# Two graph-attention layers with layer norm, adjacency bias and residual

A Trainium2 kernel in raw Bass, and a series of changes to it. Each change is traced through the code, then its result is given.

Each `layer_pass` handles 16 graphs, and each graph has 48 steps, one per pair of head and 128-row tile. The tensor engine makes scores in `s_ps`, the vector engine adds the bias and finds the row extreme, the scalar engine takes the exponential, and the tensor engine transposes the result and weighs the values into `o_ps`. Between these, `side_tasks` schedules projections, transposes and next-graph preparation on the two banks of `m_ps`, with `bank_free` waiting for the previous user of a bank. Most float32 matmul operands are split into a high and a low `F32R` part, and SP DMAs carry loads, stores and the copies into `qk_stack`. Cross-engine order comes from semaphores, most of whose targets `Graph.count`, `slot_count` and `group_count` compute, for the peeled graphs as well as for the loop over graphs 1 to 14.

## The inputs

The reference program's inputs, by name, type and shape:

~~~text
x: float32 [16, 512, 384]
adj: float32 [16, 512, 512]
L0_gnn_Wq: float32 [384, 384]
L0_gnn_bq: float32 [384]
L0_gnn_Wk: float32 [384, 384]
L0_gnn_bk: float32 [384]
L0_gnn_Wv: float32 [384, 384]
L0_gnn_bv: float32 [384]
L0_gnn_beta: float32 []
L1_gnn_Wq: float32 [384, 384]
L1_gnn_Wk: float32 [384, 384]
L1_gnn_Wv: float32 [384, 384]
L1_gnn_bv: float32 [384]
L1_gnn_Wo: float32 [384, 384]
L1_gnn_bo: float32 [384]
~~~

## The kernel

This version passes the check below.

~~~python
from contextlib import ExitStack
import concourse.bass as bass
from concourse import mybir
import numpy as np
F32 = mybir.dt.float32
F32R = mybir.dt.float32r
ALU = mybir.AluOpType
ACT = mybir.ActivationFunctionType
AX = mybir.AxisListType
B, N, D, H = 16, 512, 384, 12
HD = D // H
P = 128
T = N // P
C = D // P
GH = P // HD
G = H // GH
STEPS = H * T
PAIRS = H // 2
EPS = 1e-5
MASKED = -9000000000000000.0
BIG = 3.0e38
SPLIT_ROWS = 3 * HD
STACKS = 3
BIAS_STEPS = (5, 19, 27, 35)
LAG_TURN = 2
LAG_LO = 3
LAG_TOTAL = T + 2
LAG_WEIGH = ((8, 8, 9, 10), (7, 8, 9, 10))
LAG_COPY, LAG_OUT, LAG_NORM = T + 7, T + 8, T + 9
class Graph:
    def __init__(self, c, i=None):
        self.c, self.i = c, i
    def next(self):
        return Graph(self.c + 1, self.i)
    def prev(self):
        return Graph(self.c - 1, self.i)
    def exists(self):
        return self.i is not None or 0 <= self.c < B
    def slot(self):
        return self.c % 2
    def number(self):
        return self.c if self.i is None else self.i * 2 + self.c
    def count(self, per_graph, more):
        c = self.c * per_graph + more
        assert self.i is None or c > 0, "a wait on zero"
        return c if self.i is None else self.i * (2 * per_graph) + c
    def slot_count(self, by):
        c = by * (self.c // 2 + 1)
        return c if self.i is None else self.i * by + c
    def group_slot(self, g):
        return (G * self.c + g) % 2
    def group_count(self, g, by, back=0):
        c = by * ((G * self.c + g - back) // 2 + 1)
        return c if self.i is None else self.i * (G * by) + c
def wait(eng, sem, value):
    if not isinstance(value, int) or value > 0:
        eng.wait_ge(sem, value)
def side_tasks(layer):
    tasks = []
    def add(kind, k, off, start, parts=1):
        tasks.append((tuple(range(start, start + parts)), kind, k, off))
    for p in range(PAIRS):
        step = 2 * T * p + T + LAG_OUT
        add("turn_out", p, -(step // STEPS), step % STEPS)
    for t in range(T):
        add("value", t, 0, 3 + t)
    add("qk", 2, 0, 0, 3)
    add("qk", 3, 0, 7, 3)
    if layer == 0:
        add("qk", 4, 0, 16, 4)
        add("qk", 5, 0, 20, 5)
        for t in range(T):
            add("turn_h", t, 1, (25, 27, 28, 30)[t])
        add("qk", 0, 1, 31, 5)
        add("qk", 1, 1, 36, 5)
    else:
        for t in range(T):
            add("turn_a", t, -1, 11 + t)
        add("qk", 4, 0, 16, 4)
        add("qk", 5, 0, 20, 3)
        add("project", 0, -1, 23, 3)
        add("turn_h", 0, 1, 26)
        add("turn_h", 1, 1, 27)
        add("project", 1, -1, 28, 3)
        add("turn_h", 2, 1, 31)
        add("turn_h", 3, 1, 33)
        add("project", 2, -1, 34, 3)
        add("project", 3, -1, 36, 3)
        add("qk", 0, 1, 39, 3)
        add("qk", 1, 1, 41, 3)
    tasks.sort()
    end, placed = [-2, -1], []
    for steps, kind, k, off in tasks:
        bank = end.index(min(end))
        assert steps[0] > end[bank]
        end[bank] = steps[-1]
        placed.append((steps, kind, k, off, bank))
    return placed
def layer_pass(nc, layer, x_in, adj, w_in, b_in, beta, x_out):
    first = layer == 0
    side = side_tasks(layer)
    stats_steps = (10, 11, 13, 14) if first else (10, 18, 19, 21)
    moments_step = stats_steps[-1] + 1
    tail = max(LAG_NORM, *(steps[-1] + 2 for steps, _, _, off, _ in side if off < 0)) + 1
    names = ["q", "k", "v"] + ([] if first else ["o"])
    scale = {n: 1.0 for n in names}
    scale["q"] = float(np.float32(HD ** -0.5)) if first else float(np.float32(D ** -0.5)) / 2
    negate = -1.0 if first else -2.0
    ctx = ExitStack()
    with ctx:
        def sb(name, shape, dt=F32):
            return ctx.enter_context(nc.sbuf_tensor(f"{name}_{layer}", shape, dt))
        def psum(name, shape):
            return ctx.enter_context(nc.psum_tensor(f"{name}_{layer}", shape, F32))
        def sem(name):
            return ctx.enter_context(nc.semaphore(f"{name}_{layer}"))
        x_next = sb("x_next", [P, T, D])
        x_sb = sb("x", [P, T, D])
        bias = sb("bias", [P, 2, T, N])
        w_hi = {n: sb(f"w{n}_hi", [P, C, D], F32R) for n in names}
        w_lo = {n: sb(f"w{n}_lo", [P, C, D], F32R) for n in names}
        h = sb("h", [P, 2, D])
        ht_hi, ht_lo = (sb(f"ht_{s}", [P, C, N], F32R) for s in ("hi", "lo"))
        qk_parts = sb("qk_parts", [P, 4, N], F32R)
        qk_stack = sb("qk_stack", [SPLIT_ROWS, 2, 2, GH, N], F32R)
        v_stack = sb("v_stack", [P, T, PAIRS, 3, 2 * HD], F32R)
        masked = sb("masked", [P, 4, N])
        probs = sb("probs", [P, 4, N])
        pt_hi, pt_lo = (sb(f"pt_{s}", [P, 2, T, N], F32R) for s in ("hi", "lo"))
        out_t = sb("out_t", [P, N])
        neg_max = sb("neg_max", [P, 2, H, T])
        sums = sb("sums", [P, 2, H, T])
        rsum = sb("rsum", [P, 2, 2, T])
        stat = sb("stat", [P, T, 6])
        mean_var = sb("mean_var", [P, T, 2])
        var_eps, root0, sq, half_var, prod, fix, rstd, neg_mean, shift = (
            sb(n, [P, T]) for n in ("var_eps", "root0", "sq", "half_var", "prod", "fix", "rstd", "neg_mean", "shift"))
        eps, neg_half, one_half = (sb(n, [P, T]) for n in ("eps", "neg_half", "one_half"))
        ident = sb("ident", [P, P])
        fold = sb("fold", [P, 2 * HD])
        one_rows = sb("one_rows", [P, P], F32R)
        row_raw = sb("row_raw", [1, D])
        v_row = sb("v_row", [P, D], F32R)
        if first:
            qk_bias = sb("qk_bias", [P, 2, G])
            beta_col = sb("beta_col", [P, 1])
            scaled, hole = sb("scaled", [P, N]), sb("hole", [P, N])
            update = sb("update", [P, 2, T, 2 * HD])
        else:
            o_row = sb("o_row", [P, D], F32R)
            attn = sb("attn", [P, T, D])
            at_hi, at_lo = (sb(f"at_{s}", [P, T, C, P], F32R) for s in ("hi", "lo"))
            halves = sb("halves", [P, 2, T, N // 2])
            total = sb("total", [P, 2, H, T])
            size = sb("size", [P, 2, T])
            kept = sb("kept", [P, 2, 2, T])
        w_raw = {n: b[:].rearrange("p t n -> p (t n)")[:, 0:C * D].rearrange("p (c n) -> p c n", c=C)
                 for n, b in zip(names, (masked, probs, x_sb) if first else (masked, probs, x_sb, attn))}
        s_ps, t_ps, m_ps = (psum(n, [P, b, N]) for n, b in (("s_ps", 2), ("t_ps", 3), ("m_ps", 2)))
        o_ps = psum("o_ps", [P, N])
        w_loaded = {n: sem(f"w{n}_loaded") for n in names}
        w_upper, w_split = sem("w_upper"), sem("w_split")
        consts, consts_in = sem("consts"), sem("consts_in")
        next_loaded, x_loaded, x_stored = ([sem(f"{n}{t}") for t in range(T)]
                                           for n in ("next_loaded", "x_loaded", "x_stored"))
        adj_loaded = [sem(f"adj_loaded{s}") for s in range(2)]
        stacked = [[sem(f"stacked{s}{j}") for j in range(GH)] for s in range(2)]
        scores_done, masked_done, probs_done, turned = (
            sem(n) for n in ("scores_done", "masked_done", "probs_done", "turned"))
        hi_done, lo_done, weighed = (sem(n) for n in ("hi_done", "lo_done", "weighed"))
        out_copied, rsum_done = sem("out_copied"), sem("rsum_done")
        stat_done, mv_done, ln_steps, h_done = (sem(n) for n in ("stat_done", "mv_done", "ln_steps", "h_done"))
        made = {k: sem(f"{k}_made") for k in ("turn_h", "qk", "value", "turn_a", "project", "turn_out")}
        upper = {k: sem(f"{k}_upper") for k in ("turn_h", "qk", "value", "turn_a")}
        taken = {k: sem(f"{k}_taken") for k in ("turn_h", "qk", "value", "turn_a", "project", "turn_out")}
        per = {"turn_h": T, "qk": 2 * G, "value": T, "turn_a": T, "project": T, "turn_out": PAIRS}
        if first:
            bias_steps, bias_done, updated = sem("bias_steps"), sem("bias_done"), sem("updated")
        else:
            halved, folded, total_done, size_done, kept_done = (
                sem(n) for n in ("halved", "folded", "total_done", "size_done", "kept_done"))
        LN_STEPS = 9
        place = {(kind, k): n for n, (_, kind, k, _, _) in enumerate(side)}
        def bank_of(kind, k):
            return side[place[kind, k]][4]
        def bank_free(eng, kind, k, graph):
            job = graph.c - side[place[kind, k]][3]
            at = place[kind, k] - 1
            while at >= -2 * len(side):
                _, kind0, k0, off, bank = side[at % len(side)]
                before = Graph(job + off + at // len(side), graph.i)
                if bank == bank_of(kind, k) and before.exists():
                    wait(eng, taken[kind0], before.count(per[kind0], k0 + 1))
                    return
                at -= 1
        def tasks_at(step, graph, which):
            if step < 0:
                step, graph = step + STEPS, graph.prev()
            for steps, kind, k, off, _ in side:
                of = Graph(graph.c + off, graph.i)
                if of.exists() and (step in steps if which is None else step == steps[which]):
                    yield kind, k, of, steps
        def tile_of(step, graph, lag):
            n, g = step - lag, graph
            while n < 0:
                n, g = n + STEPS, g.prev()
            return (g, n) if n < STEPS and g.exists() else None
        def pair_of(step, graph, lag):
            at = tile_of(step, graph, lag)
            if at and at[1] % (2 * T) == T:
                return at[0], at[1] // (2 * T)
            return None
        def walk(eng, head, job):
            head(Graph(0))
            job(Graph(0), range(STEPS))
            with eng.Fori(0, (B - 2) // 2) as i:
                job(Graph(1, i), range(STEPS))
                job(Graph(2, i), range(STEPS))
            job(Graph(B - 1), range(STEPS))
            job(Graph(B), range(tail))
        block = ctx.enter_context(nc.Block())
        @block.sync
        def _(sp):
            def load_adj(g):
                wait(sp, masked_done, g.prev().count(STEPS, 0))
                sp.dma_start(bias[:, g.slot()], adj[g.number()].rearrange("(t p) n -> p t n", p=P)
                             ).then_inc(adj_loaded[g.slot()], 16)
            def load_next(g, t):
                wait(sp, h_done, g.prev().count(T, t + 1))
                sp.dma_start(x_next[:, t], x_in[g.number(), t * P:(t + 1) * P, :]).then_inc(next_loaded[t], 16)
            def load_x(g):
                for t in range(T):
                    wait(sp, x_stored[t], g.count(16, 0))
                    sp.dma_start(x_sb[:, t], x_in[g.number(), t * P:(t + 1) * P, :]).then_inc(x_loaded[t], 16)
            def store_x(g):
                for t in range(T):
                    if first:
                        wait(sp, updated, g.count(PAIRS, PAIRS))
                    else:
                        wait(sp, taken["project"], g.count(T, t + 1))
                    sp.dma_start(x_out[g.number(), t * P:(t + 1) * P, :], x_sb[:, t]).then_inc(x_stored[t], 16)
            def stack(g, grp):
                slot = g.group_slot(grp)
                wait(sp, taken["qk"], g.count(2 * G, 2 * grp + 2))
                for j in range(GH):
                    for r, pick in enumerate((slice(0, 3, 2), slice(0, 4, 3), slice(1, 3))):
                        sp.dma_start(qk_stack[r * HD:(r + 1) * HD, slot, :, j, :].bitcast(F32),
                                     qk_parts[j * HD:(j + 1) * HD, pick, :].bitcast(F32)
                                     ).then_inc(stacked[slot][j], 16)
            for t in range(T):
                load_next(Graph(0), t)
            for n, name in enumerate(names):
                sp.dma_start(w_raw[name], w_in[name].rearrange("(c p) n -> p c n", p=P)).then_inc(w_loaded[name], 16)
                if n == 0:
                    sp.dma_start(row_raw[:], b_in["v"].unsqueeze(0)).then_inc(consts_in, 16)
                    if first:
                        sp.dma_start(qk_bias[:, 0, :], b_in["q"].rearrange("(g p) -> p g", p=P),
                                     allow_slow_non_contiguous=True).then_inc(consts_in, 16)
                        sp.dma_start(qk_bias[:, 1, :], b_in["k"].rearrange("(g p) -> p g", p=P),
                                     allow_slow_non_contiguous=True).then_inc(consts_in, 16)
                        sp.dma_start(beta_col[:], beta.partition_broadcast(P)).then_inc(consts_in, 16)
            sp.dma_start(bias[:, 0], adj[0].rearrange("(t p) n -> p t n", p=P)).then_inc(adj_loaded[0], 16)
            if not first:
                sp.wait_ge(w_split, len(names) + 1)
                sp.dma_start(row_raw[:], b_in["o"].unsqueeze(0)).then_inc(consts_in, 16)
            def job(g, steps):
                if g.next().exists():
                    load_adj(g.next())
                    for t in range(T):
                        load_next(g.next(), t)
                if first and g.prev().exists():
                    store_x(g.prev())
                if g.exists():
                    stack(g, 1)
                    if first:
                        load_x(g)
                    stack(g, 2)
                if not first and g.prev().exists():
                    store_x(g.prev())
                if g.next().exists():
                    stack(g.next(), 0)
                if not first and g.exists():
                    load_x(g)
            walk(sp, lambda g: stack(g, 0), job)
            for t in range(T):
                sp.wait_ge(x_stored[t], 16 * B)
        @block.gpsimd
        def _(pool):
            nc.gpsimd.memset(ident[:], 0.0)
            nc.gpsimd.memset(fold[:], 0.0)
            nc.gpsimd.memset(one_rows[:].bitcast(F32), 0.0)
            nc.gpsimd.memset(v_row[:].bitcast(F32), 0.0)
            if not first:
                nc.gpsimd.memset(o_row[:].bitcast(F32), 0.0)
            nc.gpsimd.memset(eps[:], EPS)
            nc.gpsimd.memset(neg_half[:], -0.5)
            nc.gpsimd.memset(one_half[:], 1.5)
            nc.gpsimd.memset(v_stack[:].bitcast(F32), 0.0).then_inc(consts, 1)
            pool.wait_ge(consts, 1)
            nc.gpsimd.memset(one_rows[0:1, :].bitcast(F32), 1.0).then_inc(consts, 1)
            pool.wait_ge(consts, 2)
            nc.gpsimd.memset(one_rows[HD:HD + 1, :].bitcast(F32), 1.0).then_inc(consts, 1)
            pool.wait_ge(consts, 3)
            nc.gpsimd.affine_select(out=ident[:], in_=ident[:], compare_op=ALU.not_equal, fill=1.0, base=0,
                                    pattern=[[-1, P]], channel_multiplier=1).then_inc(consts, 1)
            for r in range(2):
                view = fold[:].rearrange("p (b c) -> p b c", b=2)
                nc.gpsimd.affine_select(out=view, in_=view, compare_op=ALU.not_equal, fill=1.0, base=-HD * r,
                                        pattern=[[-2 * HD, 2], [-1, HD]], channel_multiplier=1
                                        ).then_inc(consts, 1)
                pool.wait_ge(consts, 5 + r)
            def inverse_deviation(g):
                pool.wait_ge(mv_done, g.count(1, 1))
                wait(pool, h_done, g.count(T, 0))
                nc.gpsimd.tensor_tensor(var_eps[:], mean_var[:, :, 1], eps[:], ALU.add).then_inc(ln_steps, 1)
                pool.wait_ge(ln_steps, g.count(LN_STEPS, 1))
                nc.gpsimd.tensor_tensor(root0[:], var_eps[:], neg_half[:], ALU.pow).then_inc(ln_steps, 1)
                pool.wait_ge(ln_steps, g.count(LN_STEPS, 2))
                nc.gpsimd.tensor_tensor(sq[:], root0[:], root0[:], ALU.mult).then_inc(ln_steps, 1)
                nc.gpsimd.tensor_tensor(half_var[:], var_eps[:], neg_half[:], ALU.mult).then_inc(ln_steps, 1)
                nc.gpsimd.tensor_scalar(neg_mean[:], mean_var[:, :, 0], -1.0, None, ALU.mult).then_inc(ln_steps, 1)
                pool.wait_ge(ln_steps, g.count(LN_STEPS, 5))
                nc.gpsimd.tensor_tensor(prod[:], sq[:], half_var[:], ALU.mult).then_inc(ln_steps, 1)
                pool.wait_ge(ln_steps, g.count(LN_STEPS, 6))
                nc.gpsimd.tensor_tensor(fix[:], prod[:], one_half[:], ALU.add).then_inc(ln_steps, 1)
                pool.wait_ge(ln_steps, g.count(LN_STEPS, 7))
                nc.gpsimd.tensor_tensor(rstd[:], root0[:], fix[:], ALU.mult).then_inc(ln_steps, 1)
                pool.wait_ge(ln_steps, g.count(LN_STEPS, 8))
                nc.gpsimd.tensor_tensor(shift[:], neg_mean[:], rstd[:], ALU.mult).then_inc(ln_steps, 1)
            def make_bias(g, t):
                tile = bias[:, g.slot(), t, :]
                if t == 0:
                    pool.wait_ge(adj_loaded[g.slot()], g.slot_count(16))
                wait(pool, bias_done, g.count(T, t))
                nc.gpsimd.tensor_tensor(scaled[:], tile, beta_col[:].broadcast_to([P, N]), ALU.mult
                                        ).then_inc(bias_steps, 1)
                nc.gpsimd.tensor_scalar(hole[:], tile, 0.0, MASKED, ALU.is_le, ALU.mult).then_inc(bias_steps, 1)
                pool.wait_ge(bias_steps, g.count(2 * T, 2 * t + 2))
                nc.gpsimd.tensor_tensor(tile, scaled[:], hole[:], ALU.add).then_inc(bias_done, 1)
            def update_x(g, p):
                pool.wait_ge(taken["turn_out"], g.count(PAIRS, p + 1))
                if p == 0:
                    for t in range(T):
                        pool.wait_ge(x_loaded[t], g.count(16, 16))
                cols = x_sb[:, :, p * 2 * HD:(p + 1) * 2 * HD]
                nc.gpsimd.tensor_tensor(cols, cols, update[:, p % 2], ALU.add).then_inc(updated, 1)
            def total_of(g, n):
                u, t = n // T, n % T
                pool.wait_ge(masked_done, g.count(STEPS, n + 1))
                if t == 0:
                    wait(pool, total_done, g.count(H, u - 1))
                nc.gpsimd.tensor_tensor(halves[:, u % 2, t, :], masked[:, n % 4, 0:N // 2],
                                        masked[:, n % 4, N // 2:N], ALU.add).then_inc(halved, 1)
                if t == T - 1:
                    pool.wait_ge(halved, g.count(STEPS, n + 1))
                    for level, w in enumerate((N // 4, N // 8, N // 16)):
                        nc.gpsimd.tensor_tensor(halves[:, u % 2, :, 0:w], halves[:, u % 2, :, 0:w],
                                                halves[:, u % 2, :, w:2 * w], ALU.add).then_inc(folded, 1)
                        pool.wait_ge(folded, g.count(3 * H, 3 * u + level + 1))
            def head(g):
                if first:
                    pool.wait_ge(consts_in, 16 * 4)
                    for t in range(T):
                        make_bias(g, t)
                inverse_deviation(g)
            def job(g, steps):
                for step in steps:
                    if not first and g.exists():
                        total_of(g, step)
                    if first and g.next().exists() and step in BIAS_STEPS:
                        make_bias(g.next(), BIAS_STEPS.index(step))
                    if step == moments_step + 1 and g.exists() and g.next().exists():
                        inverse_deviation(g.next())
                    at = pair_of(step, g, LAG_NORM)
                    if first and at:
                        update_x(*at)
            walk(pool, head, job)
        @block.scalar
        def _(act):
            def apply_norm(g, t):
                if t == 0:
                    act.wait_ge(ln_steps, g.count(LN_STEPS, LN_STEPS))
                wait(act, made["turn_h"], g.count(T, max(t - 1, 0)))
                nc.scalar.activation(h[:, t % 2, :], x_next[:, t, :], ACT.Relu, bias=shift[:, t:t + 1],
                                     scale=rstd[:, t:t + 1]).then_inc(h_done, 1)
            def upper_part(kind, k, g, bank):
                act.wait_ge(made[kind], g.count(per[kind], k + 1))
                if kind == "turn_h":
                    nc.scalar.activation(ht_hi[:, :, k * P:(k + 1) * P],
                                         m_ps[:, bank, 0:D].rearrange("p (c n) -> p c n", c=C),
                                         ACT.Copy).then_inc(upper[kind], 1)
                elif kind == "turn_a":
                    nc.scalar.activation(at_hi[:, k], m_ps[:, bank, 0:D].rearrange("p (c n) -> p c n", c=C),
                                         ACT.Copy).then_inc(upper[kind], 1)
                elif kind == "value":
                    nc.scalar.activation(v_stack[:, k, :, 0:3:2, 0:HD],
                                         m_ps[:, bank, 0:D].rearrange("p (a b d) -> p a b d", b=2, d=HD),
                                         ACT.Copy).then_inc(upper[kind], 1)
                elif kind == "qk":
                    grp, which = k // 2, k % 2
                    if which == 0 and not (g.i is None and g.c == 0 and grp == 0):
                        for j in range(GH):
                            act.wait_ge(stacked[1 - g.group_slot(grp)][j], g.group_count(grp, 16 * STACKS, 1))
                    if first:
                        nc.scalar.activation(qk_parts[:, 2 * which, :], m_ps[:, bank, :], ACT.Identity,
                                             bias=qk_bias[:, which, grp:grp + 1]).then_inc(upper[kind], 1)
                    else:
                        nc.scalar.activation(qk_parts[:, 2 * which, :], m_ps[:, bank, :], ACT.Copy).then_inc(upper[kind], 1)
            for name in names:
                act.wait_ge(w_loaded[name], 16)
                nc.scalar.activation(w_hi[name][:], w_raw[name], ACT.Copy, scale=scale[name]).then_inc(w_upper, 1)
            act.wait_ge(consts_in, 16 * (4 if first else 1))
            act.wait_ge(consts, 1)
            nc.scalar.activation(v_row[0:1, :], row_raw[:], ACT.Copy).then_inc(w_upper, 1)
            if not first:
                act.wait_ge(consts_in, 32)
                nc.scalar.activation(o_row[0:1, :], row_raw[:], ACT.Copy).then_inc(w_upper, 1)
            def head(g):
                for t in range(T):
                    apply_norm(g, t)
                    upper_part("turn_h", t, g, bank_of("turn_h", t))
                for k in range(2):
                    upper_part("qk", k, g, bank_of("qk", k))
            def job(g, steps):
                for step in steps:
                    for kind, k, of, _ in tasks_at(step - 1, g, -1):
                        if kind in upper:
                            upper_part(kind, k, of, bank_of(kind, k))
                    for kind, k, of, _ in tasks_at(step + 1, g, 0):
                        if kind == "turn_h":
                            apply_norm(of, k)
                    at = pair_of(step, g, LAG_COPY)
                    if at:
                        act.wait_ge(weighed, at[0].count(STEPS, (2 * at[1] + 2) * T))
                        wait(act, made["turn_out"], at[0].count(PAIRS, at[1]))
                        nc.scalar.activation(out_t[:], o_ps[:], ACT.Copy).then_inc(out_copied, 1)
                    at = tile_of(step, g, LAG_TURN)
                    if at:
                        of, n = at
                        u, t = n // T, n % T
                        act.wait_ge(turned, of.count(STEPS, n + 1))
                        if t == 0:
                            wait(act, weighed, of.count(STEPS, (u - 1) * T))
                        nc.scalar.activation(pt_hi[:, u % 2, :, t * P:(t + 1) * P],
                                             t_ps[:, n % 3, :].rearrange("p (c q) -> p c q", c=T),
                                             ACT.Copy).then_inc(hi_done, 1)
                    if g.exists():
                        n = step
                        u, t = n // T, n % T
                        act.wait_ge(masked_done, g.count(STEPS, n + 1))
                        wait(act, turned, g.count(STEPS, n - 3))
                        if n == 0 and g.prev().exists():
                            act.wait_ge(rsum_done, g.prev().count(PAIRS, 1))
                        nc.scalar.activation(probs[:, n % 4, :], masked[:, n % 4, :], ACT.Exp,
                                             bias=neg_max[:, g.slot(), u, t:t + 1], scale=-1.0,
                                             accum_out=sums[:, g.slot(), u, t:t + 1]).then_inc(probs_done, 1)
            walk(act, head, job)
        @block.vector
        def _(dve):
            def lower_part(kind, k, g, bank):
                if kind == "project":
                    dve.wait_ge(made[kind], g.count(T, k + 1))
                    dve.wait_ge(x_loaded[k], g.count(16, 16))
                    row = x_sb[:, k, :]
                    nc.vector.tensor_tensor(row, m_ps[:, bank, 0:D], row, ALU.add).then_inc(taken[kind], 1)
                    return
                dve.wait_ge(upper[kind], g.count(per[kind], k + 1))
                if kind == "turn_h":
                    cols = slice(k * P, (k + 1) * P)
                    nc.vector.tensor_tensor(ht_lo[:, :, cols], m_ps[:, bank, 0:D].rearrange("p (c n) -> p c n", c=C),
                                            ht_hi[:, :, cols].bitcast(F32), ALU.subtract).then_inc(taken[kind], 1)
                elif kind == "turn_a":
                    nc.vector.tensor_tensor(at_lo[:, k], m_ps[:, bank, 0:D].rearrange("p (c n) -> p c n", c=C),
                                            at_hi[:, k].bitcast(F32), ALU.subtract).then_inc(taken[kind], 1)
                elif kind == "value":
                    nc.vector.tensor_tensor(v_stack[:, k, :, 0:3:2, HD:2 * HD],
                                            m_ps[:, bank, 0:D].rearrange("p (a b d) -> p a b d", b=2, d=HD),
                                            v_stack[:, k, :, 0:3:2, 0:HD].bitcast(F32), ALU.subtract
                                            ).then_inc(taken[kind], 1)
                elif kind == "qk":
                    grp, which = k // 2, k % 2
                    if first:
                        nc.vector.scalar_tensor_tensor(out=qk_parts[:, 2 * which + 1, :], in0=m_ps[:, bank, :],
                                                       scalar=qk_bias[:, which, grp:grp + 1],
                                                       in1=qk_parts[:, 2 * which, :].bitcast(F32), op0=ALU.add,
                                                       op1=ALU.subtract).then_inc(taken[kind], 1)
                    else:
                        nc.vector.tensor_tensor(qk_parts[:, 2 * which + 1, :], m_ps[:, bank, :],
                                                qk_parts[:, 2 * which, :].bitcast(F32), ALU.subtract
                                                ).then_inc(taken[kind], 1)
            def statistics(g, t):
                dve.wait_ge(next_loaded[t], g.count(16, 16))
                nc.vector.bn_stats(stat[:, t, :], x_next[:, t, :]).then_inc(stat_done, 1)
            def moments_wait(g):
                dve.wait_ge(stat_done, g.count(T, T))
                wait(dve, ln_steps, g.count(LN_STEPS, 0))
            def moments():
                for t in range(T):
                    last = nc.vector.bn_aggr(mean_var[:, t, :], stat[:, t, :])
                last.then_inc(mv_done, 1)
            for n, name in enumerate(names):
                dve.wait_ge(w_upper, n + 1)
                nc.vector.scalar_tensor_tensor(out=w_lo[name][:].rearrange("p c n -> p (c n)"),
                                               in0=w_raw[name].rearrange("p c n -> p (c n)"), scalar=scale[name],
                                               in1=w_hi[name][:].rearrange("p c n -> p (c n)").bitcast(F32),
                                               op0=ALU.mult, op1=ALU.subtract).then_inc(w_split, 1)
            if first:
                nc.vector.tensor_scalar(qk_bias[:, 0, :], qk_bias[:, 0, :], scale["q"], None, ALU.mult
                                        ).then_inc(w_split, 1)
            dve.wait_ge(w_upper, len(names) + 1)
            nc.vector.tensor_tensor(v_row[HD:HD + 1, :], row_raw[:], v_row[0:1, :].bitcast(F32), ALU.subtract
                                    ).then_inc(w_split, 1)
            if not first:
                dve.wait_ge(w_upper, len(names) + 2)
                nc.vector.tensor_tensor(o_row[HD:HD + 1, :], row_raw[:], o_row[0:1, :].bitcast(F32),
                                        ALU.subtract).then_inc(w_split, 1)
            def head(g):
                for t in range(T):
                    statistics(g, t)
                moments_wait(g)
                moments()
                for t in range(T):
                    lower_part("turn_h", t, g, bank_of("turn_h", t))
                for k in range(2):
                    lower_part("qk", k, g, bank_of("qk", k))
                if first:
                    dve.wait_ge(bias_done, T)
                else:
                    dve.wait_ge(adj_loaded[0], 16)
            def out_rows(g, p, stage):
                sl = g.slot()
                mine = slice(2 * p, 2 * p + 2)
                if stage == 0:
                    dve.wait_ge(probs_done, g.count(STEPS, (2 * p + 2) * T))
                    wait(dve, taken["turn_out"], g.count(PAIRS, p - 1))
                    nc.vector.reciprocal(rsum[:, p % 2], sums[:, sl, mine, :]).then_inc(rsum_done, 1)
                    if not first:
                        dve.wait_ge(total_done, g.count(H, 2 * p + 2))
                        wait(dve, kept_done, g.count(PAIRS, p))
                        nc.vector.scalar_tensor_tensor(
                            out=size[:].rearrange("p h t -> p (h t)"),
                            in0=neg_max[:, sl, mine, :].rearrange("p h t -> p (h t)"), scalar=0.0,
                            in1=total[:, sl, mine, :].rearrange("p h t -> p (h t)"), op0=ALU.not_equal, op1=ALU.max
                        ).then_inc(size_done, 1)
                elif stage == 1 and not first:
                    dve.wait_ge(size_done, g.count(PAIRS, p + 1))
                    dve.wait_ge(rsum_done, g.count(PAIRS, p + 1))
                    nc.vector.scalar_tensor_tensor(
                        out=kept[:, p % 2].rearrange("p h t -> p (h t)"), in0=size[:].rearrange("p h t -> p (h t)"),
                        scalar=0.0, in1=rsum[:, p % 2].rearrange("p h t -> p (h t)"), op0=ALU.is_gt, op1=ALU.mult
                    ).then_inc(kept_done, 1)
                elif stage == 2:
                    dve.wait_ge(made["turn_out"], g.count(PAIRS, p + 1))
                    factor = rsum if first else kept
                    if first:
                        dve.wait_ge(rsum_done, g.count(PAIRS, p + 1))
                        wait(dve, updated, g.count(PAIRS, p - 1))
                        out = update[:, p % 2].rearrange("p t (h d) -> p t h d", h=2)
                    else:
                        dve.wait_ge(kept_done, g.count(PAIRS, p + 1))
                        if p == 0:
                            wait(dve, made["turn_a"], g.count(T, 0))
                        out = attn[:, :, p * 2 * HD:(p + 1) * 2 * HD].rearrange("p t (h d) -> p t h d", h=2)
                    by = factor[:, p % 2].rearrange("p h t -> p t h").unsqueeze(3).broadcast_to([P, T, 2, HD])
                    nc.vector.tensor_tensor(out, m_ps[:, bank_of("turn_out", p), 0:N // 2].rearrange("p (t h d) -> p t h d", t=T, h=2), by,
                                            ALU.mult).then_inc(taken["turn_out"], 1)
            def job(g, steps):
                for step in steps:
                    for kind, k, of, _ in tasks_at(step - 2, g, -1):
                        if kind != "turn_out":
                            lower_part(kind, k, of, bank_of(kind, k))
                    if g.exists() and g.next().exists():
                        if step in stats_steps:
                            statistics(g.next(), stats_steps.index(step))
                        if step == moments_step:
                            moments_wait(g.next())
                    for stage, lag in enumerate((LAG_COPY, LAG_OUT, LAG_NORM)):
                        at = pair_of(step, g, lag)
                        if at:
                            out_rows(*at, stage)
                    if not first:
                        at = tile_of(step, g, LAG_TOTAL)
                        if at and at[1] % T == 0:
                            of, u = at[0], at[1] // T
                            dve.wait_ge(folded, of.count(3 * H, 3 * u + 3))
                            nc.vector.tensor_reduce(total[:, of.slot(), u, :], halves[:, u % 2, :, 0:N // 16], AX.X,
                                                    ALU.add).then_inc(total_done, 1)
                    if g.exists():
                        n = step
                        dve.wait_ge(scores_done, g.count(STEPS, n + 1))
                        if n == 0 and not (g.i is None and g.c == 0):
                            if first:
                                dve.wait_ge(bias_done, g.count(T, T))
                            else:
                                dve.wait_ge(adj_loaded[g.slot()], g.slot_count(16))
                        wait(dve, probs_done, g.count(STEPS, n - 3))
                        if not first:
                            wait(dve, halved, g.count(STEPS, n - 3))
                    at = tile_of(step, g, LAG_LO)
                    if at:
                        of, n = at
                        u, t = n // T, n % T
                        dve.wait_ge(hi_done, of.count(STEPS, n + 1))
                        dst = (slice(None), u % 2, slice(None), slice(t * P, (t + 1) * P))
                        nc.vector.tensor_tensor(pt_lo[dst], t_ps[:, n % 3, :].rearrange("p (c q) -> p c q", c=T),
                                                pt_hi[dst].bitcast(F32), ALU.subtract).then_inc(lo_done, 1)
                    if g.exists():
                        n = step
                        u, t = n // T, n % T
                        nc.vector.tensor_tensor_reduce(
                            out=masked[:, n % 4, :], in0=s_ps[:, n % 2, :], in1=bias[:, g.slot(), t, :], scale=negate,
                            scalar=BIG, op0=ALU.add, op1=ALU.min, accum_out=neg_max[:, g.slot(), u, t:t + 1]
                        ).then_inc(masked_done, 1)
                        if step == moments_step and g.next().exists():
                            moments()
            walk(dve, head, job)
        @block.tensor
        def _(pe):
            def three_passes(out, a_hi, a_lo, b_hi, b_lo, row, part, parts):
                terms = [(a[c], b[c]) for c in range(C) for a, b in ((a_hi, b_hi), (a_hi, b_lo), (a_lo, b_hi))]
                if row is not None:
                    terms.append((one_rows[:], row[:]))
                for n in range(len(terms) * part // parts, len(terms) * (part + 1) // parts):
                    last = nc.tensor.matmul(out, *terms[n], start=n == 0, stop=n == len(terms) - 1)
                return last
            def make(kind, k, g, part=0, parts=1):
                out = m_ps[:, bank_of(kind, k), :]
                if part == 0:
                    bank_free(pe, kind, k, g)
                if kind == "turn_h":
                    pe.wait_ge(h_done, g.count(T, k + 1))
                    for c in range(C):
                        last = nc.tensor.transpose(out[:, c * P:(c + 1) * P], h[:, k % 2, c * P:(c + 1) * P], ident[:])
                elif kind == "turn_a":
                    pe.wait_ge(taken["turn_out"], g.count(PAIRS, PAIRS))
                    for c in range(C):
                        last = nc.tensor.transpose(out[:, c * P:(c + 1) * P], attn[:, k, c * P:(c + 1) * P], ident[:])
                elif kind == "project":
                    if part == 0:
                        pe.wait_ge(taken["turn_a"], g.count(T, k + 1))
                    last = three_passes(out[:, 0:D], *([x[:, k, c, :] for c in range(C)] for x in (at_hi, at_lo)),
                                        *([w["o"][:, c, :] for c in range(C)] for w in (w_hi, w_lo)), o_row, part, parts)
                elif kind == "value":
                    pe.wait_ge(taken["turn_h"], g.count(T, T))
                    rows = slice(k * P, (k + 1) * P)
                    last = three_passes(out[:, 0:D], *([x[:, c, rows] for c in range(C)] for x in (ht_hi, ht_lo)),
                                        *([w["v"][:, c, :] for c in range(C)] for w in (w_hi, w_lo)), v_row, part, parts)
                elif kind == "qk":
                    if part == 0:
                        pe.wait_ge(taken["turn_h"], g.count(T, T))
                    name, cols = "qk"[k % 2], slice(k // 2 * P, (k // 2 + 1) * P)
                    last = three_passes(out, *([w[name][:, c, cols] for c in range(C)] for w in (w_hi, w_lo)),
                                        *([x[:, c, :] for c in range(C)] for x in (ht_hi, ht_lo)), None, part, parts)
                elif kind == "turn_out":
                    pe.wait_ge(out_copied, g.count(PAIRS, k + 1))
                    for t in range(T):
                        last = nc.tensor.matmul(out[:, t * 2 * HD:(t + 1) * 2 * HD], out_t[:, t * P:(t + 1) * P],
                                                fold[:], start=True, stop=True)
                if part == parts - 1:
                    last.then_inc(made[kind], 1)
            def weigh(g, u, c):
                if c == 0:
                    pe.wait_ge(lo_done, g.count(STEPS, (u + 1) * T))
                    if u % 2 == 0:
                        wait(pe, out_copied, g.count(PAIRS, u // 2))
                if u == 0:
                    pe.wait_ge(taken["value"], g.count(T, c + 1))
                values = v_stack[:, c, u // 2].rearrange("p a b -> p (a b)")
                values = values[:, 0:P] if u % 2 == 0 else values[:, 2 * HD:2 * HD + P]
                nc.tensor.matmul(o_ps[:], values, pt_hi[:, u % 2, c, :], start=u % 2 == 0 and c == 0, stop=False)
                nc.tensor.matmul(o_ps[:], values, pt_lo[:, u % 2, c, :], start=False,
                                 stop=u % 2 == 1 and c == T - 1).then_inc(weighed, 1)
            pe.wait_ge(consts, 6)
            pe.wait_ge(w_split, len(names) + 2)
            def head(g):
                for t in range(T):
                    make("turn_h", t, g)
                for k in range(2):
                    make("qk", k, g)
            def job(g, steps):
                for step in steps:
                    if g.exists():
                        n = step
                        u, t = n // T, n % T
                        grp, j = u // GH, u % GH
                        slot = g.group_slot(grp)
                        if t == 0:
                            pe.wait_ge(stacked[slot][j], g.group_count(grp, 16 * STACKS))
                        wait(pe, masked_done, g.count(STEPS, n - 1))
                        nc.tensor.matmul(s_ps[:, n % 2, :], qk_stack[:, slot, 0, j, t * P:(t + 1) * P],
                                         qk_stack[:, slot, 1, j, :], start=True, stop=True).then_inc(scores_done, 1)
                    for lag in range(LAG_WEIGH[0][-1], LAG_WEIGH[1][0] - 1, -1):
                        at = tile_of(step, g, lag)
                        if at and at[1] % T == 0:
                            u = at[1] // T
                            for c in range(T):
                                if LAG_WEIGH[u % 2][c] == lag:
                                    weigh(at[0], u, c)
                    at = tile_of(step, g, LAG_TURN)
                    if at:
                        of, n = at
                        pe.wait_ge(probs_done, of.count(STEPS, n + 1))
                        wait(pe, lo_done, of.count(STEPS, n - 2))
                        for c in range(T):
                            last = nc.tensor.transpose(t_ps[:, n % 3, c * P:(c + 1) * P],
                                                       probs[:, n % 4, c * P:(c + 1) * P], ident[:])
                        last.then_inc(turned, 1)
                    for kind, k, of, parts in tasks_at(step, g, None):
                        make(kind, k, of, parts.index(step), len(parts))
            walk(pe, head, job)
def graph_attention_kernel(nc, x, adj, q0, bq0, k0, bk0, v0, bv0, beta, q1, k1, v1, bv1, o1, bo1, out):
    between = nc.dram_tensor("between_dram", (B, N, D), F32, kind="Internal").ap()
    layer_pass(nc, 0, x, adj, {"q": q0, "k": k0, "v": v0}, {"q": bq0, "k": bk0, "v": bv0}, beta, between)
    layer_pass(nc, 1, between, adj, {"q": q1, "k": k1, "v": v1, "o": o1}, {"v": bv1, "o": bo1}, None, out)
def kernel(**inputs):
    import numpy as _np
    import concourse.bacc as _bacc
    from concourse import mybir as _mybir
    from concourse.bass_utils import run_bass_kernel_spmd as _run
    nc = _bacc.Bacc("TRN2", target_bir_lowering=False, num_devices=1, dynamic_dma_scratch_size=1024)
    names = ["x", "adj", "L0_gnn_Wq", "L0_gnn_bq", "L0_gnn_Wk", "L0_gnn_bk", "L0_gnn_Wv", "L0_gnn_bv",
             "L0_gnn_beta", "L1_gnn_Wq", "L1_gnn_Wk", "L1_gnn_Wv", "L1_gnn_bv", "L1_gnn_Wo", "L1_gnn_bo"]
    transposed = {"L1_gnn_Wq", "L1_gnn_Wk", "L1_gnn_Wv", "L1_gnn_Wo"}
    arrays, args = {}, []
    for name in names:
        a = _np.asarray(inputs[name])
        a = a.T if name in transposed else a
        a = _np.ascontiguousarray(a.reshape(1) if a.ndim == 0 else a)
        arrays[f"in_{name}_dram"] = a
        args.append(nc.dram_tensor(f"in_{name}_dram", a.shape, _mybir.dt.from_np(a.dtype), kind="ExternalInput").ap())
    out = nc.dram_tensor("out_dram", (16, 512, 384), _mybir.dt.float32, kind="ExternalOutput").ap()
    graph_attention_kernel(nc, *args, out)
    r = _run(nc, [arrays], core_ids=[0])
    return r.results[0]["out_dram"]
~~~

## The check

Each version is built for the chip and then run in the instruction-level simulator with its race detector on. The run must end, and the outputs must be finite and agree with the reference within bounds. A version can fail by a data race (a PSUM bank conflict among them), a semaphore race, a deadlock, NaN or inf, wrong values, a read of memory that it has not written, or a refusal by the build. The simulator fills memory that was never written with NaN and refuses most reads of bytes that still belong to an earlier tile.

## Change 1, to the kernel above

~~~diff
--- before.py
+++ after.py
@@ -85,9 +85,9 @@
         add("turn_h", 2, 1, 31)
         add("turn_h", 3, 1, 33)
         add("project", 2, -1, 34, 3)
-        add("project", 3, -1, 36, 3)
-        add("qk", 0, 1, 39, 3)
-        add("qk", 1, 1, 41, 3)
+        add("qk", 0, 1, 37, 3)
+        add("qk", 1, 1, 40, 3)
+        add("project", 3, -1, 43, 3)
     tasks.sort()
     end, placed = [-2, -1], []
     for steps, kind, k, off in tasks:
@@ -127,6 +127,8 @@
         masked = sb("masked", [P, 4, N])
         probs = sb("probs", [P, 4, N])
         pt_hi, pt_lo = (sb(f"pt_{s}", [P, 2, T, N], F32R) for s in ("hi", "lo"))
+        raw = [p[:].bitcast(F32).rearrange("p a t n -> p a (t n)") for p in (pt_hi, pt_lo)]
+        w_raw = {n: raw[k // 2][:, k % 2, 0:C * D].rearrange("p (c n) -> p c n", c=C) for k, n in enumerate(names)}
         out_t = sb("out_t", [P, N])
         neg_max = sb("neg_max", [P, 2, H, T])
         sums = sb("sums", [P, 2, H, T])
~~~

The change moves layer 1's last `project` task behind the two `qk` tasks made ahead for the next graph, and adds an earlier definition of `w_raw` as views of `pt_hi` and `pt_lo`. Two things are to be checked: whether the `w_raw` views in force during weight loading name bytes free until `w_split`, and whether `project` 3 is taken within `tail` and before anything waits on `store_x`.

The added `w_raw` stands before the one built from `(masked, probs, x_sb, attn)`, and that later line rebinds the name, so the `pt_hi` and `pt_lo` views are never used. The buffers in force are next written by work behind `pe.wait_ge(w_split, len(names) + 2)`, so they are free while the weights load.

`project` 3 holds steps 43 to 45. `tail` becomes 45 + 2 + 1 = 48, which includes the vector engine's take at step 47. `stack(g.next(), 0)`, queued behind `store_x`, feeds step 0 of the following job, after that take.

The banks of `m_ps` decide. After sorting, `turn_out` 4 is entry 0 on bank 0, `qk` 2 is entry 1 on bank 1, and `project` 3 is the last entry, on bank 1. Tracing `job(Graph(1, i), ...)`, `bank_free` for `qk` 2 skips entry 0 and reaches `project` 3 with offset -1: `before` is `Graph(1 - 1 - 1, i)`. Its `exists()` is true because `i` is set, and `count(4, 4)` forms -4 + 4 = 0. `assert self.i is None or c > 0` stops the build.

Verdict: the build refuses it.

Result: the version was refused by the build.

~~~text
AssertionError: a wait on zero
  line 711, in job: make(kind, k, of, parts.index(step), len(parts))
  line 631, in make: bank_free(pe, kind, k, g)
  line 195, in bank_free: wait(eng, taken[kind0], before.count(per[kind0], k0 + 1))
  line 45, in count: assert self.i is None or c > 0, "a wait on zero"
~~~

## Change 2, to the kernel above

~~~diff
--- before.py
+++ after.py
@@ -24,7 +24,6 @@
 BIAS_STEPS = (5, 19, 27, 35)
 LAG_TURN = 2
 LAG_LO = 3
-LAG_TOTAL = T + 2
 LAG_WEIGH = ((8, 8, 9, 10), (7, 8, 9, 10))
 LAG_COPY, LAG_OUT, LAG_NORM = T + 7, T + 8, T + 9
 class Graph:
@@ -76,8 +75,8 @@
     else:
         for t in range(T):
             add("turn_a", t, -1, 11 + t)
-        add("qk", 4, 0, 16, 4)
-        add("qk", 5, 0, 20, 3)
+        add("qk", 4, 0, 15, 4)
+        add("qk", 5, 0, 19, 4)
         add("project", 0, -1, 23, 3)
         add("turn_h", 0, 1, 26)
         add("turn_h", 1, 1, 27)
@@ -579,7 +578,7 @@
                         if at:
                             out_rows(*at, stage)
                     if not first:
-                        at = tile_of(step, g, LAG_TOTAL)
+                        at = tile_of(step, g, T + 1)
                         if at and at[1] % T == 0:
                             of, u = at[0], at[1] // T
                             dve.wait_ge(folded, of.count(3 * H, 3 * u + 3))
@@ -638,7 +637,7 @@
                 elif kind == "project":
                     if part == 0:
                         pe.wait_ge(taken["turn_a"], g.count(T, k + 1))
-                    last = three_passes(out[:, 0:D], *([x[:, k, c, :] for c in range(C)] for x in (at_hi, at_lo)),
+                    last = three_passes(out[:, 0:D], *([x[:, k % 2, c, :] for c in range(C)] for x in (at_hi, at_lo)),
                                         *([w["o"][:, c, :] for c in range(C)] for w in (w_hi, w_lo)), o_row, part, parts)
                 elif kind == "value":
                     pe.wait_ge(taken["turn_h"], g.count(T, T))
~~~

The change takes the layer 1 `total` reduction one step earlier, starts `qk` 4 and 5 one step earlier, and makes `project` index `at_hi` and `at_lo` by `k % 2`. Two things are to be checked: whether the wait on `folded` at lag `T + 1` can always be met, and whether `project` reads the slot of `at_hi` and `at_lo` that `turn_a` wrote for the same `k`.

`total_of` does the folds of head `u` at step 4u + 3, after `masked_done` reaches 4u + 4, which the vector engine supplies in its own step 4u + 3. The reduction at lag `T + 1` runs in step 4u + 5, before that step's wait on `scores_done`. The pool's other cross-engine wait in `total_of`, `total_done` for `u - 1` heads, was met by the reduction in step 4u - 3, and `inverse_deviation`, at pool step 23, waits on the vector engine's step 22 and on earlier work. The wait on `folded` can always be met. `qk` 4 at steps 15 to 18 and `qk` 5 at 19 to 22 still get a free bank each.

`upper_part` writes `at_hi[:, k]` and `lower_part` writes `at_lo[:, k]` for `k` from 0 to 3; both buffers have `T` = 4 slots. `project` now reads `x[:, k % 2, c, :]`. For `k` 0 and 1 the slots agree. For `k` 2 and 3 it reads slots 0 and 1, finished attention rows 0 to 255 of the same graph, and adds their projection to `x_sb[:, 2]` and `x_sb[:, 3]`. The semaphores are all met, so nothing stops the run, and output rows 256 to 511 of every graph carry the wrong attention term.

Verdict: it gives wrong values.

Result: the version gave wrong values.

~~~text
output 0 (16, 512, 384): relative error 7.384e-02 (under 2e-2 is asked for); farthest at (4, 363, 186): -3.3079874515533447 for -2.603687047958374
~~~

## Change 3, to the kernel above

This one passes the check and is taken as given; a later change starts from it.

~~~diff
--- before.py
+++ after.py
@@ -653,7 +653,7 @@
                                         *([x[:, c, :] for c in range(C)] for x in (ht_hi, ht_lo)), None, part, parts)
                 elif kind == "turn_out":
                     pe.wait_ge(out_copied, g.count(PAIRS, k + 1))
-                    for t in range(T):
+                    for t in range(T * part // parts, T * (part + 1) // parts):
                         last = nc.tensor.matmul(out[:, t * 2 * HD:(t + 1) * 2 * HD], out_t[:, t * P:(t + 1) * P],
                                                 fold[:], start=True, stop=True)
                 if part == parts - 1:
~~~

## Change 4, on top of change 3

~~~diff
--- before.py
+++ after.py
@@ -21,12 +21,15 @@
 BIG = 3.0e38
 SPLIT_ROWS = 3 * HD
 STACKS = 3
+QK_TERMS, VALUE_TERMS = 3 * C, 3 * C + 1
+RATE = (7.4, 8.2)
+GAP = 2
 BIAS_STEPS = (5, 19, 27, 35)
 LAG_TURN = 2
 LAG_LO = 3
 LAG_TOTAL = T + 2
 LAG_WEIGH = ((8, 8, 9, 10), (7, 8, 9, 10))
-LAG_COPY, LAG_OUT, LAG_NORM = T + 7, T + 8, T + 9
+LAG_COPY, LAG_OUT, LAG_NORM = T + 7, T + 9, T + 11
 class Graph:
     def __init__(self, c, i=None):
         self.c, self.i = c, i
@@ -56,50 +59,63 @@
     if not isinstance(value, int) or value > 0:
         eng.wait_ge(sem, value)
 def side_tasks(layer):
-    tasks = []
-    def add(kind, k, off, start, parts=1):
-        tasks.append((tuple(range(start, start + parts)), kind, k, off))
+    values = [(tuple(3 + t for _ in range(VALUE_TERMS)), "value", t, 0) for t in range(T)]
+    outs = []
     for p in range(PAIRS):
         step = 2 * T * p + T + LAG_OUT
-        add("turn_out", p, -(step // STEPS), step % STEPS)
-    for t in range(T):
-        add("value", t, 0, 3 + t)
-    add("qk", 2, 0, 0, 3)
-    add("qk", 3, 0, 7, 3)
+        outs.append(((step % STEPS, step % STEPS + 1), "turn_out", p, -(step // STEPS)))
+    early = ("qk", 3, 0, 0)
     if layer == 0:
-        add("qk", 4, 0, 16, 4)
-        add("qk", 5, 0, 20, 5)
-        for t in range(T):
-            add("turn_h", t, 1, (25, 27, 28, 30)[t])
-        add("qk", 0, 1, 31, 5)
-        add("qk", 1, 1, 36, 5)
+        rate = RATE[0]
+        order = ([("qk", 4, 0, 7), ("qk", 5, 0, 14)] + [("turn_h", t, 1, 0) for t in range(T)]
+                 + [("qk", 0, 1, 0), ("qk", 1, 1, 31), ("qk", 2, 1, 39)])
     else:
-        for t in range(T):
-            add("turn_a", t, -1, 11 + t)
-        add("qk", 4, 0, 16, 4)
-        add("qk", 5, 0, 20, 3)
-        add("project", 0, -1, 23, 3)
-        add("turn_h", 0, 1, 26)
-        add("turn_h", 1, 1, 27)
-        add("project", 1, -1, 28, 3)
-        add("turn_h", 2, 1, 31)
-        add("turn_h", 3, 1, 33)
-        add("project", 2, -1, 34, 3)
-        add("project", 3, -1, 36, 3)
-        add("qk", 0, 1, 39, 3)
-        add("qk", 1, 1, 41, 3)
-    tasks.sort()
-    end, placed = [-2, -1], []
-    for steps, kind, k, off in tasks:
-        bank = end.index(min(end))
-        assert steps[0] > end[bank]
-        end[bank] = steps[-1]
-        placed.append((steps, kind, k, off, bank))
+        rate = RATE[1]
+        order = ([("qk", 4, 0, 7)] + [("turn_a", t, -1, 12) for t in range(T)] + [("qk", 5, 0, 14)]
+                 + [("turn_h", t, 1, 0) for t in range(T)] + [("project", k, -1, 0) for k in range(3)]
+                 + [("qk", 0, 1, 0), ("project", 3, -1, 0), ("qk", 1, 1, 31), ("qk", 2, 1, 39)])
+    parts = {"qk": (QK_TERMS, 1.0), "project": (VALUE_TERMS, 0.75), "turn_h": (1, 1.5), "turn_a": (1, 1.5)}
+    def base(step):
+        return 5 + {0: 2, 1: 2, 2: 2, 7: -2}.get(step % (2 * T), 0) + (7.5 if step in range(3, 3 + T) else 0)
+    tasks = [((0, 0, 0, 1, 1, 1, 2, 2, 2), *early[:3])] + values + outs
+    busy = [[], []]
+    placed = []
+    def fits(bank, steps, gap):
+        return all(steps[-1] + gap <= t[0] or t[-1] + gap <= steps[0] for t in busy[bank])
+    def place(task, gap):
+        for bank in sorted(range(2), key=lambda b: max([t[-1] for t in busy[b] if t[0] <= task[0][0]], default=-1)):
+            if fits(bank, task[0], gap):
+                busy[bank].append(task[0])
+                placed.append((*task, bank))
+                return True
+        return False
+    for task in sorted(tasks):
+        assert place(task, 1)
+    credit, step = 0.0, 7
+    for kind, k, off, after in order:
+        count, cost = parts[kind]
+        start = max(step, after)
+        while True:
+            now, left, steps = start, min(credit, 3.0) if start > step else credit, []
+            if start > step:
+                left += rate - base(start)
+            while len(steps) < count:
+                if left >= cost - 0.5:
+                    steps.append(now)
+                    left -= cost
+                else:
+                    now += 1
+                    left += rate - base(now)
+            if place((tuple(steps), kind, k, off), GAP):
+                break
+            start += 1
+        credit, step = left, steps[-1]
+    placed.sort()
     return placed
 def layer_pass(nc, layer, x_in, adj, w_in, b_in, beta, x_out):
     first = layer == 0
     side = side_tasks(layer)
-    stats_steps = (10, 11, 13, 14) if first else (10, 18, 19, 21)
+    stats_steps = (3, 4, 5, 6)
     moments_step = stats_steps[-1] + 1
     tail = max(LAG_NORM, *(steps[-1] + 2 for steps, _, _, off, _ in side if off < 0)) + 1
     names = ["q", "k", "v"] + ([] if first else ["o"])
@@ -265,9 +281,9 @@
                 sp.dma_start(row_raw[:], b_in["o"].unsqueeze(0)).then_inc(consts_in, 16)
             def job(g, steps):
                 if g.next().exists():
-                    load_adj(g.next())
                     for t in range(T):
                         load_next(g.next(), t)
+                    load_adj(g.next())
                 if first and g.prev().exists():
                     store_x(g.prev())
                 if g.exists():
@@ -419,7 +435,7 @@
                 for t in range(T):
                     apply_norm(g, t)
                     upper_part("turn_h", t, g, bank_of("turn_h", t))
-                for k in range(2):
+                for k in range(3):
                     upper_part("qk", k, g, bank_of("qk", k))
             def job(g, steps):
                 for step in steps:
@@ -521,7 +537,7 @@
                 moments()
                 for t in range(T):
                     lower_part("turn_h", t, g, bank_of("turn_h", t))
-                for k in range(2):
+                for k in range(3):
                     lower_part("qk", k, g, bank_of("qk", k))
                 if first:
                     dve.wait_ge(bias_done, T)
@@ -675,7 +691,7 @@
             def head(g):
                 for t in range(T):
                     make("turn_h", t, g)
-                for k in range(2):
+                for k in range(3):
                     make("qk", k, g)
             def job(g, steps):
                 for step in steps:
@@ -706,7 +722,9 @@
                                                        probs[:, n % 4, c * P:(c + 1) * P], ident[:])
                         last.then_inc(turned, 1)
                     for kind, k, of, parts in tasks_at(step, g, None):
-                        make(kind, k, of, parts.index(step), len(parts))
+                        for part, at in enumerate(parts):
+                            if at == step:
+                                make(kind, k, of, part, len(parts))
             walk(pe, head, job)
 def graph_attention_kernel(nc, x, adj, q0, bq0, k0, bk0, v0, bv0, beta, q1, k1, v1, bv1, o1, bo1, out):
     between = nc.dram_tensor("between_dram", (B, N, D), F32, kind="Internal").ap()
~~~

The change replaces the fixed side-task table with a rate-based placement, makes `qk` 2 one graph ahead, lengthens the output lags, and moves statistics and input loads earlier. Two things are to be checked: whether every placed task stays below `STEPS` and meets the engines' waits in a satisfiable order, and whether each `stack` writes a `qk_stack` slot only after the last score matmul reading it.

In layer 1 `project` 3 lands on steps 40 to 43 and leaves credit -0.3. Steps 44 to 46 add 3.2 each, so `qk` 1 takes three terms at each, on bank 0, ending at 46. `qk` 2 starts with 5.5 at step 47: five terms there, four at 48 to 50, which no step reaches.

`qk` 5, `qk` 1 and `qk` 3 end at steps 20, 46 and 2, behind the last scores of the groups whose slots `stack` reuses, at 15, 31 and 47.

The vector engine takes a task other than `turn_out` two steps after its end. At step 0 of `job(Graph(0), ...)`, `tasks_at(step - 2, g, -1)` turns -2 into step 46 of `Graph(-1)`; offset 1 makes `of` `Graph(0)`, which exists. `head` already took this `qk` 1, so bank 0 is read again, behind an `upper["qk"]` wait already met. `qk` 3 shares bank 0; its `bank_free` needs `taken["qk"]` at 2, supplied by `head`, and its first six terms are written in steps 0 and 1, before any positive `masked_done` wait. Nothing orders the two. The unfinished `qk` 2 belongs to graph 1, hence later.

Verdict: it fails with a data race.

Result: the version failed with a data race.

~~~text
PsumBankConflict: PSUM bank conflict (core 0): DVE READ(m_ps_1) and the earlier PE WRITE(m_ps_1) both use PSUM bank 5, partitions 0-31, and nothing orders them: the earlier instruction is PE instruction #7503 and engine DVE is only synchronized with PE instructions through #7495. Two engines may not access one 2048-byte PSUM bank within the same 32-partition quadrant at the same time, reads included and whether or not their bytes overlap (here partitions 0-127 on PE and 0-127 on DVE): the bank is one single-ported RAM per partition and the hardware does not arbitrate. On trn2 the NEFF runs to completion and NRT reports TRAINIUM_NC_ERROR_TYPE_PSUM_COLLISION (NRT_EXEC_COMPLETED_WITH_ERR, code 1004), a colliding read can return corrupted data and a colliding Activation or DVE write is mostly dropped; measured for every pairing of a PE write, an Activation read or write and a DVE read or write in one block, clean across quadrants and across banks. Order the two with a semaphore wait, or put them on different banks. (neuron-cc's scheduler fences such pairs, in a pass concourse does not run; Tile serializes the accesses to each PSUM bank.)
[cut]
~~~

## Change 5, to the kernel above

~~~diff
--- before.py
+++ after.py
@@ -99,7 +99,8 @@
 def layer_pass(nc, layer, x_in, adj, w_in, b_in, beta, x_out):
     first = layer == 0
     side = side_tasks(layer)
-    stats_steps = (10, 11, 13, 14) if first else (10, 18, 19, 21)
+    ahead = sum(kind == "qk" and off == 1 for _, kind, _, off, _ in side)
+    stats_steps = (4, 5, 6, 7)
     moments_step = stats_steps[-1] + 1
     tail = max(LAG_NORM, *(steps[-1] + 2 for steps, _, _, off, _ in side if off < 0)) + 1
     names = ["q", "k", "v"] + ([] if first else ["o"])
~~~

The change computes the next graph's layer-norm statistics at steps 4 to 7 in both layers and adds an unused count named `ahead`. Two things are to be checked: whether `next_loaded` can reach its count without work that itself waits on the vector engine's step 4, and whether `mean_var`, `rstd` and `shift` are rewritten only after their last readers for the current graph have finished.

In `job(g, steps)` SP issues `load_adj(g.next())`, which waits for `masked_done` at 48 per earlier graph, all before step 0 of `g`. `load_next(g.next(), t)` then waits for `h_done` of `g`, produced in the previous job or in `head`. The last entries queued ahead of them are `stack(g, 0)`, which needs `qk` 1 taken at step 42 or 45 of the previous job or in `head`, and in layer 1 `load_x`, which needs earlier stores. None depends on the vector engine's step 4, so `next_loaded` reaches its count.

`mean_var` is rewritten by `moments()` at step 8. `moments_wait` first requires `ln_steps` at 9 per graph through `g`, so the pool's two reads of `mean_var` are complete. `rstd` and `shift` are rewritten by `inverse_deviation(g.next())` at pool step 9. It waits for `mv_done`, and for `h_done` at 4 per graph through `g`; that semaphore is incremented by the very activations that read `rstd` and `shift`. The vector engine issues `moments()` in step 8 without needing pool step 9, so no circle forms. `ahead` is read nowhere.

Verdict: it passes the check.

Result: the version passed the check.
